# A change to a kernel

A Trainium2 kernel in raw Bass. Each change is traced through the code before it is run; then its result is given, and at the end why.

## The inputs

The reference program's inputs, by name, type and shape:

~~~text
x: float32 [6250, 128]
src: int32 [206250]
dst: int32 [206250]
L0_gnn_W1: float32 [128, 128]
L0_gnn_b1: float32 [128]
L0_gnn_W2: float32 [256, 128]
L0_gnn_b2: float32 [128]
L0_gnn_W3: float32 [128, 128]
L0_gnn_b3: float32 [128]
L1_gnn_we_dst: float32 [128]
L1_gnn_we_src: float32 [128]
L1_gnn_be: float32 []
L1_gnn_w_proj: float32 [128, 128]
L1_gnn_b_proj: float32 [128]
L1_gnn_w1: float32 [256, 128]
L1_gnn_b1: float32 [128]
L1_gnn_w2: float32 [128, 128]
L1_gnn_b2: float32 [128]
L1_gnn_gamma: float32 [128]
L1_gnn_beta: float32 [128]
~~~

## The kernel

This version passes the check below. Parts that the changes do not touch are left out, as marked.

~~~python
import concourse.bass as bass
from concourse import mybir
from contextlib import ExitStack
N = 6250
E = 206250
F = 128
T = 128
TILES = -(-E // T)
PASS = 52
PASSES = TILES // PASS
GT = 4
GROUPS = PASS // GT
SC = PASS // 2
HC = SC // 2
HALVES = 2 * PASSES
QG = -(-SC // GT)
AHEAD = 4
# ... lines 18 to 22 left out
COLS = TILES // ROWS
CH = 512
CHUNKS = N // CH
SB = CH // 128
STEPS = CHUNKS + 1
# ... lines 28 to 34 stand in the diff
SLOPE = 0.01
# ... lines 36 to 41 stand in the diff
          w1, bb1, w2, bb2, gamma, beta, out):
    fp32, bf16, i32 = mybir.dt.float32, mybir.dt.bfloat16, mybir.dt.int32
    ALU, ACT = mybir.AluOpType, mybir.ActivationFunctionType
    ds = bass.ds
    nc.disable_value_cache = True
    p_tab = nc.dram_tensor("p_tab", (NP, F), fp32, kind="Internal").ap()
    q_tab = nc.dram_tensor("q_tab", (NP, F), fp32, kind="Internal").ap()
    x1_tab = nc.dram_tensor("x1_tab", (NP, TAB), fp32, kind="Internal").ap()
    meta = nc.dram_tensor("meta", (5, TILES * T), bf16, kind="Internal").ap()
    ld_d = nc.dram_tensor("ld_d", (1, NP), fp32, kind="Internal").ap()
# ... lines 52 to 55 left out
    with ctx:
        def sb(name, shape, dt=fp32):
            return ctx.enter_context(nc.sbuf_tensor(name, shape, dt))
        def sem(name):
            return ctx.enter_context(nc.semaphore(name))
        iota_2 = sb("iota_2", [128, 128, 2])
        iota_w = iota_2[:, :, 0]
        ident, iota_n, ones = sb("ident", [128, 128]), sb("iota_n", [128, 128]), sb("ones", [128, 128])
        W1s, W2s, Wpq, W3s = sb("W1s", [128, 128]), sb("W2s", [128, 2, 128]), sb("Wpq", [128, 2, 128]), sb("W3s", [128, 128])
        wprojs, w1s, w2s = sb("wprojs", [128, 128]), sb("w1s", [128, 2, 128]), sb("w2s", [128, 128])
# ... lines 66 to 73 stand in the diff
        base = rows[64:65, :].bitcast(i32)
        blk = rows[32:33, :]
        res = rows[96:97, :]
        X = sb("X", [128, BLOCKS, TAB])
        accT = sb("accT", [128, NP])
        G = sb("G", [128, PASS, TAB])
        ZW = 21760
        Z = sb("Z", [128, ZW])
# ... lines 82 to 88 stand in the diff
            for s in shape:
                n *= s
            words = n if dt != bf16 else n // 2
            assert top[0] + words <= ZW
            part = Z[:, top[0]:top[0] + words]
            top[0] += words
            assert top[0] <= ZW, top[0]
            if dt != fp32:
                part = part.bitcast(dt)
            if len(shape) == 2:
                part = part.rearrange("p (a b) -> p a b", a=shape[0])
            if len(shape) == 3:
                part = part.rearrange("p (a b c) -> p a b c", a=shape[0], b=shape[1])
            return part
# ... lines 103 to 113 left out
        OH = [z([CH]) for _ in range(3)]
        M1 = [z([CH]) for _ in range(3)]
        S = [z([CH]) for _ in range(3)]
        STs = [z([CH]) for _ in range(3)]
        EOH = [z([GT, 128]) for _ in range(3)]
        top[0] = 0
        cacc = z([NP])
        H = cacc
        z2 = top[0]
        near = z([2, SC * T], bf16)
# ... lines 124 to 131 stand in the diff
        ldB = z([128])
        lw_b = EW[AHEAD - 1].rearrange("p a b -> p (a b)")[:, 0:LW]
        mts = [z([3, T], bf16) for _ in range(2)]
        fw, bk, mM, low, lg = (z([T]) for _ in range(5))
        dif, exd = z([T + 1]), z([T + 1])
        top[0] = z4
        LW3 = z([TILES, 3], bf16)
# ... lines 139 to 151 stand in the diff
        carry = sb("carry", [128, 1])
        evr = sb("evr", [128, 2, 2, SC])
        bank = [ctx.enter_context(nc.psum_tensor(f"bank{i}", [128, 512], fp32)) for i in range(8)]
        weights_in, first_in, src_in, dst_in, base_in = (sem(n) for n in ("weights_in", "first_in", "src_in", "dst_in", "base_in"))
        x_in = [sem(f"x_in{i}") for i in range(len(X_TURNS))]
        consts, pads, prep, ident_ok, wsub_ok = sem("consts"), sem("pads"), sem("prep"), sem("ident_ok"), sem("wsub_ok")
        wproj_ok = sem("wproj_ok")
        w1_tr, w1_cp, fold_mm, fold_ok = sem("w1_tr"), sem("w1_cp"), sem("fold_mm"), sem("fold_ok")
        xt_tr, xt_cp, pq_mm, pq_ev = (sem(n) for n in ("xt_tr", "xt_cp", "pq_mm", "pq_ev"))
        pq_out = [sem(f"pq_out{i}") for i in range(4)]
        meta_out, cont_out, list_tr, list_ev = sem("meta_out"), sem("cont_out"), sem("list_tr"), sem("list_ev")
        landed = [sem(f"landed{g}") for g in range(GROUPS)]
        win_in = [sem(f"win_in{g}") for g in range(GROUPS)]
# ... lines 165 to 173 stand in the diff
        rows_landed = [sem(f"rows_landed{i}") for i in range(4)]
        x1_back = sem("x1_back")
        ld_put, lw_ok, near_in = [sem(f"ld_put{i}") for i in range(2)], sem("lw_ok"), [sem(f"near_in{i}") for i in range(2)]
        sq2_a, oh2_ok, z_ld, z_mm, low_ok, lg_ok, sc_ok, last_tr, run_ok, run_tr, cr, dif_ok, exp_ok, ev_tr, ev_ok = (sem(n) for n in (
            "sq2_a", "oh2_ok", "z_ld", "z_mm", "low_ok", "lg_ok", "sc_ok", "last_tr", "run_ok", "run_tr", "cr", "dif_ok", "exp_ok", "ev_tr", "ev_ok"))
# ... lines 179 to 188 stand in the diff
                eng.wait_ge(s, n)
        def settle(eng, name):
            eng.sem_inc(turns[name], 1)
        def over(eng, full, stages, width=None, tail=None):
            lag = max(k for k, _ in stages)
            first = 4
            def step(h, p, static):
                for k, f in stages:
                    if static and not 0 <= h - k <= full:
                        continue
                    f(h - k, (p - k) % 2, tail if static and h - k == full else width)
            for h in range(first):
                step(h, h % 2, True)
            assert lag <= first and full % 2 == 0
            with eng.Fori(first // 2, full // 2) as i:
                step(i * 2, 0, False)
                step(i * 2 + 1, 1, False)
            for h in range(full, full + 1 + lag):
                step(h, h % 2, True)
        def in_turn(n, stages):
            for step in range(n + max(k for k, _ in stages)):
                for k, f in stages:
                    if 0 <= step - k < n:
                        f(step - k)
        def groups(stages):
            in_turn(K0, [(k, lambda n, f=f: f(n, n % GROUPS)) for k, f in stages])
# ... lines 215 to 219 left out
        def bases(engine, t, n):
            _, got = nc.values_load_multi_w_load_instructions(base[0:1, ds(t, n)], engines=(engine,), min_val=0, max_val=NP - 128,
                                                             skip_runtime_bounds_check_because="a destination is a node, so below N")
            return got
        def load_x(eng, turn):
            for h in X_TURNS[turn]:
                if h < CHUNKS:
                    eng.dma_start(X[:, h * SB:(h + 1) * SB, 0:F], x[h * CH:(h + 1) * CH, :].rearrange("(p b) f -> p b f", b=SB)).then_inc(x_in[turn], 16)
                else:
                    eng.dma_start(X[0:LP, SB * CHUNKS:BLOCKS, 0:F], x[CHUNKS * CH:N - LR, :].rearrange("(p b) f -> p b f", b=SB)).then_inc(x_in[turn], 16)
                    eng.dma_start(X[LP:LP + 1, SB * CHUNKS:SB * CHUNKS + LR, 0:F], x[N - LR:N, :].rearrange("(p b) f -> p b f", b=LR)).then_inc(x_in[turn], 16)
        def x_ready(eng, h):
            for turn, steps in enumerate(X_TURNS):
                if h in steps:
                    eng.wait_ge(x_in[turn], 16 * (len(steps) + (CHUNKS in steps)))
        def lists_out(eng, ks):
# ... lines 236 to 244 stand in the diff
            return a.rearrange("f (b q) -> f q b", b=SB)
        def places(s):
            return LWd[:, s, :].rearrange("p (j m) -> p j m", m=SP3 + 3)[:, :, 0:3]
        def tiles_of(c):
            return c * LW, min(TILES, (c + 1) * LW)
# ... lines 250 to 253 left out
        def _(sp):
# ... lines 255 to 277 left out
            def spread(i, half):
                a, b = ((0, 7), (7, GROUPS))[half]
                after(sp, scan_ok, (i - 1) * GROUPS + b)
                for k in range(2):
                    sp.dma_start(bc[:, k, a * CH:b * CH],
                                 meta[k:k + 1, ds(i * (PASS * T) + a * CH, (b - a) * CH)].broadcast_to([128, (b - a) * CH])).then_inc(bc_in[half], 16)
            for k in range(K0):
                i, g = divmod(k, GROUPS)
# ... lines 286 to 288 left out
                if k == GROUPS:
                    with nc.allow_non_contiguous_dma(reason="one number for each tile"):
# ... lines 291 to 308 stand in the diff
                sp.dma_start(near[:, s, :], meta[4:5, ds(q * (SC * T), SC * T)].broadcast_to([128, SC * T])).then_inc(near_in[s], 16)
                after(sp, dif_ok, q - 1)
                sp.dma_start(mts[s][0:SC], meta[1:4, ds(q * (SC * T), SC * T)].rearrange("k (t e) -> t k e", e=T)).then_inc(meta_in[s], 16)
# ... lines 312 to 314 left out
            for h in range(STEPS):
                sp.dma_start(X[:, h * SB:(h + 1) * SB, 0:F], x1_tab[h * CH:(h + 1) * CH, 0:F].rearrange("(p b) f -> p b f", b=SB)).then_inc(x1_back, 16)
            sp.wait_ge(sum_ok, TILES)
            sp.dma_start(den_d[:, :], cacc[127:128, 0:N]).then_inc(den_out, 16)
            sp.wait_ge(den_out, 16)
            sp.dma_start(dens[0:RP, :], den_d[0, :].rearrange("(p c) -> p c", p=RP)).then_inc(den_in, 16)
            sp.wait_ge(inv_ok, 1)
# ... lines 322 to 338 stand in the diff
            end = (COLS - 1) * whole
            nc.gpsimd.memset(ident[:, :], 0.0).then_inc(turns["pool"], 1)
            pool.wait_ge(turns["pool"], 1)
            nc.gpsimd.affine_select(out=ident[:, :], in_=ident[:, :], compare_op=ALU.not_equal, fill=1.0, base=0,
# ... lines 343 to 345 left out
            pool.dma_start(S0[0:ROWS - 1, COLS - 1, :], src[end:(TILES - 1) * T].rearrange("(p e) -> p e", e=T)).then_inc(src_in, 16)
# ... lines 347 to 371 left out
            for p in range(4):
                pool.wait_ge(pq_out[p], 32 * len(range(p, STEPS, 4)))
            def gather(to, of, t):
                return pool.indirect_dma_start(to, None, of, bass.IndirectOffsetOnAxis(ap=srcT[:, t:t + 1], axis=0))
            for k in range(PASSES * GROUPS):
                g = k % GROUPS
                after(pool, x_mm, k - GROUPS + 1)
                for j in range(GT):
                    gather(G[:, g * GT + j, 0:F], q_tab[:, :], k * GT + j).then_inc(landed[g], 16)
# ... lines 381 to 398 stand in the diff
                    gather(ring(q * SC + j), x1_tab[:, :], q * SC + j).then_inc(rows_landed[q % 4], 16)
        @block.scalar
        def _(act):
            for to, of in ((W1s[:, :], W1[:, :]), (W2s[:, :, :], W2.rearrange("(a k) n -> k a n", a=2)),
                           (brow[:, 0, :], b2.rearrange("(a n) -> a n", a=1).broadcast_to([128, 128]))):
                act.dma_start(to, of).then_inc(first_in, 16)
            with nc.allow_non_contiguous_dma(reason="a vector"):
                act.dma_start(B1, b1.rearrange("(n a) -> n a", a=1)).then_inc(first_in, 16)
# ... lines 407 to 422 left out
            in_turn(STEPS, [(0, x_evacs)])
            act.dma_start(W3s[:, :], W3[:, :]).then_inc(weights_in, 16)
            for to, of in ((wprojs[0:127, :], w_proj[1:128, :]),
                           (wprojs[127:128, :], b_proj.rearrange("(a n) -> a n", a=1)), (wproj0[:, :], w_proj[0:1, :].broadcast_to([128, 128])),
                           (w1s[:, :, :], w1.rearrange("(a k) n -> k a n", a=2)), (w2s[:, :], w2[:, :]),
                           (wsrc_row[:, :], we_src.rearrange("(a n) -> a n", a=1).broadcast_to([128, 128]))):
# ... lines 429 to 435 stand in the diff
            keep_list(endT, 2)
            act.wait_ge(prep, 6)
# ... lines 438 to 444 stand in the diff
                    act.wait_ge(bc_in[g // 7], k // GROUPS * 32 + 32)
                nc.scalar.activation(SQ[k % 3], bc[:, 0, g * CH:(g + 1) * CH], ACT.Square, bias=neg_p).then_inc(dist_ok, 1)
            def one_hot(k, g):
                act.wait_ge(dist_ok, k + 1)
                nc.scalar.activation(OH[k % 3], SQ[k % 3], ACT.Relu, bias=ones[:, 0:1], scale=-1.0).then_inc(oh_ok, 1)
            def relu(k, g):
# ... lines 451 to 453 left out
                nc.scalar.activation(M1[k % 3], bank[k % 2][:, :], ACT.Relu).then_inc(relu_ok, 1)
            def evac(k, g):
                if k + 3 >= K0:
                    act.wait_ge(o_mm, k - 2)
                act.wait_ge(s_tr, k + 1)
# ... lines 459 to 485 stand in the diff
                    act.wait_ge(near_in[s], (q - s) * 8 + 16)
                after(act, oh2_ok, i)
                nc.scalar.activation(SQ2, near[:, s, c * HC * T:(c + 1) * HC * T], ACT.Square, bias=neg_p).then_inc(sq2_a, 1)
            def near_hot(q, s, c):
                act.wait_ge(sq2_a, 2 * q + c + 1)
                after(act, z_ld, 2 * (q - 1) + c + 1)
                nc.scalar.activation(OH2[c], SQ2, ACT.Relu, bias=ones[:, 0:1], scale=-1.0).then_inc(oh2_ok, 1)
# ... lines 493 to 551 left out
            def relu1(c, p, w):
                act.wait_ge(h1_mm, c + 1)
                after(act, h2_mm, c - 1)
                nc.scalar.activation(h1[p][:, 0:w], bank[2 + p][:, 0:w], ACT.Relu, bias=BB1).then_inc(h1_ok, 1)
            def relu2(c, p, w):
                act.wait_ge(h2_mm, c + 1)
                settle(act, "act")
                nc.scalar.activation(H[:, ds(c * CH, w)], bank[4 + p][:, 0:w], ACT.Relu, bias=BB2).then_inc(h2_ok, 1)
            over(act, CHUNKS, [(0, spread_inv), (1, expo), (2, relu1), (3, relu2)], width=CH, tail=N - CHUNKS * CH)
# ... lines 561 to 573 stand in the diff
            pe.wait_ge(first_in, 64)
            nc.tensor.transpose(bank[6][:, 0:128], W1s[:, :], ident[:, :]).then_inc(w1_tr, 1)
# ... lines 576 to 578 left out
            nc.tensor.matmul(bank[6][:, 256:512], B1.broadcast_to([128, 128]), wpq, start=True, stop=True)
            nc.tensor.matmul(bank[7][:, 0:256], W1T, wpq, start=True, stop=True).then_inc(fold_mm, 1)
            def tr_x(h):
                x_ready(pe, h)
                after(pe, xt_cp, h - 1)
                for b in range(SB):
                    last = nc.tensor.transpose(bank[h % 2][:, b * 128:(b + 1) * 128], X[:, h * SB + b, 0:F], ident[:, :])
                last.then_inc(xt_tr, 1)
            def mm_pq(h):
# ... lines 588 to 591 left out
                for b in range(SB):
                    last = nc.tensor.matmul(bank[2 + h % 2 * 2 + b // 2][:, b % 2 * 256:(b % 2 + 1) * 256], xTs[h % 2][:, b * 128:(b + 1) * 128],
                                            Wf, start=True, stop=True)
                last.then_inc(pq_mm, 1)
            def tr_list(of, n, need):
                pe.wait_ge(prep, need)
                for c in range(COLS):
# ... lines 599 to 601 left out
                    nc.tensor.transpose(bank[6 + u % 2][:, c % 4 * ROWS:(c % 4 + 1) * ROWS], of[0:ROWS, c, :],
                                        ident[0:ROWS, 0:ROWS]).then_inc(list_tr, 1)
# ... lines 604 to 606 left out
                    tr_list(srcF, 0, 1)
            in_turn(STEPS, [(0, tr_x), (1, mm_pqs)])
# ... lines 609 to 615 stand in the diff
                pe.wait_ge(landed[g], i * 64 + 64)
                pe.wait_ge(win_in[g], i * 64 + 64)
                pe.wait_ge(oh_ok, k + 1)
                for j in range(GT):
                    o = bank[k % 2][:, j * 128:(j + 1) * 128]
                    nc.tensor.matmul(o, G[:, g * GT + j, 0:F], ident[:, :], start=True, stop=False, is_transpose=True)
                    last = nc.tensor.matmul(o, Pwin[:, g * GT + j, :], OH[k % 3][:, j * 128:(j + 1) * 128], start=False, stop=True)
                last.then_inc(x_mm, 1)
# ... lines 624 to 627 left out
            def tr_s(k, g):
# ... lines 629 to 631 left out
                for j in range(GT):
                    last = nc.tensor.transpose(bank[4 + k % 2][:, j * 128:(j + 1) * 128], S[k % 3][:, j * 128:(j + 1) * 128], ident[:, :])
                last.then_inc(s_tr, 1)
            def pick(k, g):
# ... lines 636 to 638 left out
                for j in range(GT):
                    last = nc.tensor.matmul(bank[6 + k % 2][:, j * 128:(j + 1) * 128], STs[k % 3][:, j * 128:(j + 1) * 128],
# ... lines 641 to 665 stand in the diff
                if c == 0:
                    pe.wait_ge(base_rows, 2)
                    pe.wait_ge(ldB_in, 16)
                    pe.wait_ge(x1t_ok, STEPS)
                after(pe, lw3_ok, c - 1)
                nc.tensor.matmul(blks[0:BLOCKS, 0:b - a], ones[32:33, 0:BLOCKS], blk[:, a:b], start=True, stop=True)
                nc.tensor.matmul(ress[:, 0:b - a], ones[96:97, :], res[:, a:b], start=True, stop=True).then_inc(blk_mm, 1)
            def pick_windows(c):
                a, b = tiles_of(c)
                _, _, low_w, high_w = chunk_banks(c)
# ... lines 676 to 678 left out
            def dst_logit(q, s, j):
# ... lines 680 to 683 left out
                done = nc.tensor.matmul(bank[4 + s][0:SP3, 0:T], LWd[:, s, j * SP3:(j + 1) * SP3], OH2[j // HC][:, j % HC * T:(j % HC + 1) * T],
# ... lines 685 to 707 left out
            def sums(n):
# ... lines 709 to 711 left out
                for j, t in enumerate(tiles_in(n)):
                    last = nc.tensor.matmul(bank[n % 4][:, j * 128:(j + 1) * 128], ring(t)[:, 1:F + 1], EW[n % (AHEAD + 1)][:, j, :], start=True, stop=True)
# ... lines 714 to 755 left out
            def mm_h1(c, p, w):
# ... lines 757 to 759 left out
                nc.tensor.matmul(bank[2 + p][:, 0:w], w1s[:, 1, :], accT[:, ds(c * CH, w)], start=False, stop=True).then_inc(h1_mm, 1)
            def mm_h2(c, p, w):
                pe.wait_ge(h1_ok, c + 1)
                after(pe, h2_ok, c - 1)
                nc.tensor.matmul(bank[4 + p][:, 0:w], w2s[:, :], h1[p][:, 0:w], start=True, stop=True).then_inc(h2_mm, 1)
            pe.wait_ge(sum_ok, TILES)
# ... lines 766 to 778 stand in the diff
            done = [0]
            def chain(ins):
                done[0] += 1
                ins.then_inc(turns["dve"], 1)
                dve.wait_ge(turns["dve"], done[0])
            R = slice(0, ROWS)
# ... lines 785 to 794 left out
            bias = brow[:, :, :].rearrange("p a n -> p (a n)")
# ... lines 796 to 835 left out
            def scan(k, g):
# ... lines 837 to 840 left out
            def ends(*tiles):
                def f(k, g):
                    for j in tiles:
                        made = v.tensor_scalar(EOH[k % 3][:, j, :], iota_w, endT[:, k * GT + j:k * GT + j + 1], None, ALU.is_equal)
                    if j == GT - 1:
                        made.then_inc(eoh_ok, 1)
                return f
            def add_up(j):
                def f(k, g):
                    if j == 0:
                        at[0] = bases(mybir.EngineType.DVE, k * GT, GT)
                        dve.wait_ge(o_mm, k + 1)
                    win = accT[:, ds(at[0][j], 128)]
# ... lines 854 to 910 stand in the diff
                dve.wait_ge(low_ok, q + 1)
# ... lines 912 to 916 left out
                v.tensor_tensor_scan(out=fw[0:SC, :], data0=starts, data1=lg[0:SC, :], initial=NEG, op0=ALU.add, op1=ALU.max).then_inc(sc_ok, 1)
                v.tensor_tensor_scan(out=bk[0:SC, ::-1], data0=finishes[:, ::-1], data1=lg[0:SC, ::-1], initial=NEG, op0=ALU.add, op1=ALU.max).then_inc(sc_ok, 1)
# ... lines 919 to 947 left out
            def split_windows(c):
                a, b = tiles_of(c)
                _, ress, low_w, high_w = (x[:, 0:b - a] for x in chunk_banks(c))
# ... lines 951 to 961 left out
            def weigh(n, j):
# ... lines 963 to 966 left out
                made = v.tensor_scalar(EW[n % (AHEAD + 1)][:, j, :], iota_w, relT[:, t:t + 1], evr[:, q % 2, 0, t % SC:t % SC + 1], ALU.is_equal, ALU.mult)
                if t + 1 == tiles_in(n).stop:
                    made.then_inc(ew_ok, 1)
            def sum_up(n, j, at):
# ... lines 971 to 973 left out
                win = cacc[:, ds(at, 128)]
                after(dve, sum_ok, t)
                v.scalar_tensor_tensor(out=win, in0=win, scalar=evr[:, n // QG % 2, 1, t % SC:t % SC + 1], in1=bank[n % 4][:, j * 128:(j + 1) * 128],
                                       op0=ALU.mult, op1=ALU.add).then_inc(sum_ok, 1)
# ... lines 978 to 984 stand in the diff
                for step in steps:
# ... lines 986 to 990 left out
            for n in range(HALVES * QG):
# ... lines 992 to 994 left out
                made = n + AHEAD
# ... lines 996 to 1016 left out
            def signs(c, p, w):
# ... lines 1018 to 1020 left out
                v.tensor_scalar(mn[p][:, 0:w], Y[p][:, 0:w], 0.0, None, ALU.min).then_inc(mm_ok, 1)
            def elu(c, p, w):
# ... lines 1023 to 1025 left out
                v.scalar_tensor_tensor(out=ctxb[p][:, 0:w], in0=ex[p][:, 0:w], scalar=-1.0, in1=mx[p][:, 0:w], op0=ALU.add, op1=ALU.add).then_inc(ctx_ok, 1)
            def col_stats(c, p, w):
# ... lines 1028 to 1034 stand in the diff
            over(dve, CHUNKS, [(0, ratio), (0, signs), (1, elu), (4, col_stats)], width=CH, tail=N - CHUNKS * CH)
            dve.wait_ge(bn_ok, CHUNKS + 1)
            v.bn_aggr(bnmv[:, :], bnst[:, :, :].rearrange("p a b -> p (a b)")).then_inc(aff_ok, 2)
            dve.wait_ge(aff_ok, 3)
            v.reciprocal(scl[:, :], scl[:, :]).then_inc(aff_ok, 1)
            dve.wait_ge(aff_ok, 4)
            v.tensor_tensor(scl[:, :], scl[:, :], GAM, ALU.mult).then_inc(aff_ok, 1)
            dve.wait_ge(aff_ok, 5)
# ... lines 1043 to 1057 stand in the diff
def kernel(**inputs):
    import numpy as _np
# ... lines 1060 to 1072 left out
~~~

## The check

Each version is built for the chip and then run in the instruction-level simulator with its race detector on. The run must end, and the outputs must be finite and agree with the reference within bounds. A version can fail by a data race, a semaphore race, a deadlock, NaN or inf, wrong values, a read of memory that it has not written, or a refusal by the build. The simulator fills memory that was never written with NaN and refuses most reads of bytes that still belong to an earlier tile. The race detector takes semaphore waits and drains, with what follows from them, as order. Queue order serves between TensorE's matmuls and transposes, except in the row-tile case below; on another engine it does not order a compute instruction's write after an earlier compute instruction's read, whatever the distance. It also counts as data races, when nothing orders them, two engines on one PSUM bank and 32-partition quadrant, reads included; two matmuls from different row tiles of one tiling mode into one bank and quadrant; and two Pool instructions in which different Q7 cores both read or both write the same 16 partitions, the cores being counted from each operand's start partition. A wait on an engine's compute instruction covers its earlier compute instructions. Most reads of SBUF or PSUM bytes last written under another tensor's name are refused, padding included.

## Change 1, to the kernel above

~~~diff
--- before.py
+++ after.py
@@ -28,7 +28,6 @@
 BLOCKS = SB * STEPS
 NP = BLOCKS * 128
 LP, LR = divmod(N - CHUNKS * CH, SB)
-EVEN, ODD = (STEPS + 1) // 2, STEPS // 2
 RP = 125
 TAB = 132
 EPS = 1e-5
@@ -36,6 +35,8 @@
 NEG = -1.0e38
 X_TURNS = ((0, 1), (2, 4), (6, 8, 10), (3, 5, 7), (9, 11, 12))
 K0 = PASSES * GROUPS
+BATCHES = ((0, 2), (3, 5), (6, 8), (9, 10), (11, 12))
+NBANKS, NSTG, NLAG = 6, 4, 4
 assert TILES == PASS * PASSES == ROWS * COLS and PASS == GT * GROUPS
 assert CHUNKS % 2 == 0 and LP > 0 and LR > 0 and N % RP == 0
 def build(nc, x, src, dst, W1, b1, W2, b2, W3, b3, we_dst, we_src, be, w_proj, b_proj,
@@ -66,8 +67,8 @@
         brow = sb("brow", [128, 2, 128])
         wsrc_row = sb("wsrc_row", [128, 128])
         wproj0 = sb("wproj0", [128, 128])
-        cols = sb("cols", [128, 10])
-        B1, B3, BB1, BB2, GAM, BET, WDST, BE, neg_p, pos_p = (cols[:, i:i + 1] for i in range(10))
+        cols = sb("cols", [128, 11])
+        B1, B3, BB1, BB2, GAM, BET, WDST, BE, neg_p, pos_p, WSRC = (cols[:, i:i + 1] for i in range(11))
         srcT, relT, endT = sb("srcT", [128, TILES], i32), sb("relT", [128, TILES]), sb("endT", [128, TILES])
         rows = sb("rows", [128, TILES])
         cont = rows[0:1, :]
@@ -82,7 +83,8 @@
         stats = sb("stats", [128, BLOCKS, 6])
         mean, var, rstd, nmr, tmp = (sb(n, [128, BLOCKS]) for n in ("mean", "var", "rstd", "nmr", "tmp"))
         bnst, bnmv = sb("bnst", [128, CHUNKS + 1, 6]), sb("bnmv", [128, 2])
-        scl, shf, eps = sb("scl", [128, 1]), sb("shf", [128, 1]), sb("eps", [128, 1])
+        scl, shf, eps, wsum = (sb(n, [128, 1]) for n in ("scl", "shf", "eps", "wsum"))
+        xw, lsd = sb("xw", [128, BLOCKS]), sb("lsd", [128, BLOCKS])
         top = [0]
         def z(shape, dt=fp32):
             n = 1
@@ -124,8 +126,8 @@
         SQ2 = z([HC * T], bf16)
         OH2 = [z([HC * T], bf16) for _ in range(2)]
         z4 = top[0]
-        nrm = [z([SB, 128]) for _ in range(2)]
-        lrows = [z([SB * 2, 128]) for _ in range(2)]
+        more_stg = [z([CH]) for _ in range(NSTG - 2)]
+        lrows = [z([CH]) for _ in range(2)]
         LWd = z([2, SC * (SP3 + 3)], bf16)
         z3 = [z([T]) for _ in range(2)]
         EW = [z([GT, 128]) for _ in range(AHEAD)]
@@ -139,13 +141,12 @@
         EW.append(z([GT, 128]))
         top[0] = z2
         rec, Y, mn, mx, ex, ctxb, h1 = ([z([CH]) for _ in range(2)] for _ in range(7))
-        outs = [z([SB, 128]) for _ in range(2)]
+        outs = [z([SB, 128]) for _ in range(2)] + [r.rearrange("p (a b) -> p a b", a=SB) for r in rec]
         inv = z([N])[0:1, :]
         contS = sb("contS", [128, COLS])
         dens = sb("dens", [128, N // RP])
-        stg = [sb(f"stg{i}", [128, CH]) for i in range(2)]
-        lrow = [lrows[p].rearrange("p a b -> p (a b)")[0:1, 0:CH] for p in range(2)]
-        lprod = [lrows[p][:, SB:2 * SB, :] for p in range(2)]
+        stg = [sb(f"stg{i}", [128, CH])[:, :] for i in range(2)] + more_stg
+        lrow = [lrows[p][0:1, :] for p in range(2)]
         run = sb("run", [128, 2, SC + 1])
         sel = sb("sel", [128, SC])
         hot0, hot1, lw_f = (endT[:, i * LW:(i + 1) * LW] for i in range(3))
@@ -165,9 +166,9 @@
         bc_in = [sem(f"bc_in{i}") for i in range(2)]
         dist_ok, oh_ok, x_mm, relu_ok, v_mm, scan_ok, s_tr, st_ok, eoh_ok, o_mm, acc_ok = (sem(n) for n in (
             "dist_ok", "oh_ok", "x_mm", "relu_ok", "v_mm", "scan_ok", "s_tr", "st_ok", "eoh_ok", "o_mm", "acc_ok"))
-        n1_st, n1_tr, n1_add, n1_bn, stat_ok, sq_ok = (sem(n) for n in ("n1_st", "n1_tr", "n1_add", "n1_bn", "stat_ok", "sq_ok"))
-        sc1_ok, nm_ok, lp_ok, ls_ok, cp_ok, n1_t2, x1t_ok, ld_mm, ldb_ok, tab_out = (sem(n) for n in (
-            "sc1_ok", "nm_ok", "lp_ok", "ls_ok", "cp_ok", "n1_t2", "x1t_ok", "ld_mm", "ldb_ok", "tab_out"))
+        n1_st, n1_tr, n1_dots, n1_bn, n1_var, n1_sq, n1_sc, n1_nm, xw_ok = (sem(n) for n in (
+            "n1_st", "n1_tr", "n1_dots", "n1_bn", "n1_var", "n1_sq", "n1_sc", "n1_nm", "xw_ok"))
+        ls_ok, n1_t2, x1t_ok, ld_mm, ldb_ok, tab_out = (sem(n) for n in ("ls_ok", "n1_t2", "x1t_ok", "ld_mm", "ldb_ok", "tab_out"))
         cleared = sem("cleared")
         z3_ok, ldB_in, base_rows, blk_mm, hot_ok, win_mm, lw3_ok = (sem(n) for n in ("z3_ok", "ldB_in", "base_rows", "blk_mm", "hot_ok", "win_mm", "lw3_ok"))
         meta_in = [sem(f"meta_in{i}") for i in range(2)]
@@ -179,10 +180,10 @@
         ew_ok, t_mm, sum_ok = sem("ew_ok"), sem("t_mm"), sem("sum_ok")
         y_ok, c_mm, mm_ok, ex_ok, ctx_ok, h1_mm, h1_ok, h2_mm, h2_ok, bn_ok = (sem(n) for n in (
             "y_ok", "c_mm", "mm_ok", "ex_ok", "ctx_ok", "h1_mm", "h1_ok", "h2_mm", "h2_ok", "bn_ok"))
-        aff_ok, n2_st, n2_tr, n2_add, n2_bn, stat2_ok, sq2_ok, sc2_ok, nm2_ok = (sem(n) for n in (
-            "aff_ok", "n2_st", "n2_tr", "n2_add", "n2_bn", "stat2_ok", "sq2_ok", "sc2_ok", "nm2_ok"))
+        aff_ok, n2_st, n2_tr, n2_bn, n2_var, n2_sq, n2_sc, n2_nm = (sem(n) for n in (
+            "aff_ok", "n2_st", "n2_tr", "n2_bn", "n2_var", "n2_sq", "n2_sc", "n2_nm"))
         den_out, den_in, inv_ok, rec_ok = (sem(n) for n in ("den_out", "den_in", "inv_ok", "rec_ok"))
-        out_done = [sem(f"out_done{i}") for i in range(2)]
+        out_done = [sem(f"out_done{i}") for i in range(4)]
         turns = {e: sem(f"turns_{e}") for e in ("pool", "act", "dve", "dve_waits", "pe", "sp")}
         def after(eng, s, n):
             if not isinstance(n, int) or n > 0:
@@ -236,9 +237,11 @@
             for k in ks:
                 eng.dma_start(meta[k, :].rearrange("(c p e) -> p c e", p=ROWS, e=T), metaS[0:ROWS, k]).then_inc(meta_out, 16)
         def step_of(h):
-            return X[:, ds(h * SB, SB), 0:F]
-        def block_of(h, b):
-            return X[:, ds(h * SB + b, 1), 0:F].rearrange("p a b -> p (a b)")
+            return X[:, h * SB:(h + 1) * SB, 0:F]
+        def blocks(a):
+            return a.rearrange("p (b f) -> p b f", b=SB)
+        def one_of(a, b):
+            return a.rearrange("f (q b) -> f b q", b=SB)[:, b, :]
         def in_order(a):
             return a.rearrange("f (q b) -> f q b", b=SB)
         def by_block(a):
@@ -291,18 +294,17 @@
                         sp.dma_start(cont_d[0, :].rearrange("(c p) -> p c", p=ROWS), contS[0:ROWS, :]).then_inc(cont_out, 16)
                     sp.wait_ge(cont_out, 16)
                     sp.dma_start(cont, cont_d[:, :]).then_inc(cont_out, 16)
-            def store_tab(h, p, w):
-                sp.wait_ge(cp_ok, h + 1)
+            def store_tab(h):
+                sp.wait_ge(n1_nm, h + 1)
                 sp.wait_ge(ls_ok, h + 1)
-                settle(sp, "sp")
-                sp.dma_start(x1_tab[ds(h * CH, CH), :].rearrange("(p b) f -> p b f", b=SB), X[:, ds(h * SB, SB), :]).then_inc(tab_out, 16)
-            def store_ld(h, p, w):
+                sp.dma_start(x1_tab[h * CH:(h + 1) * CH, :].rearrange("(p b) f -> p b f", b=SB), X[:, h * SB:(h + 1) * SB, :]).then_inc(tab_out, 16)
+            def store_ld(h):
                 sp.wait_ge(ldb_ok, h + 1)
-                settle(sp, "sp")
-                sp.dma_start(ld_d[:, ds(h * CH, CH)], lrow[p]).then_inc(ld_put[p], 16)
-            over(sp, CHUNKS, [(0, store_tab), (1, store_ld)])
-            sp.wait_ge(ld_put[0], 16 * EVEN)
-            sp.wait_ge(ld_put[1], 16 * ODD)
+                sp.dma_start(ld_d[:, h * CH:(h + 1) * CH], lrow[h % 2]).then_inc(ld_put[h % 2], 16)
+            in_turn(STEPS, [(0, store_tab)])
+            in_turn(STEPS, [(0, store_ld)])
+            for p in range(2):
+                sp.wait_ge(ld_put[p], 16 * len(range(p, STEPS, 2)))
             sp.dma_start(ldB[0:BLOCKS, :], ld_d[0, :].rearrange("(b p) -> b p", p=128)).then_inc(ldB_in, 16)
             def load_group(q, s):
                 after(sp, sq2_a, 2 * (q - 1))
@@ -322,17 +324,17 @@
             sp.dma_start(inv_d[0, :].rearrange("(p c) -> p c", p=RP), dens[0:RP, :]).then_inc(den_out, 16)
             sp.wait_ge(den_out, 32)
             sp.dma_start(inv, inv_d[:, :]).then_inc(den_in, 16)
-            def store_out(h, p, w):
-                sp.wait_ge(nm2_ok, h + 1)
-                settle(sp, "sp")
-                if w:
-                    sp.dma_start(out[CHUNKS * CH:N - LR, :].rearrange("(p b) f -> p b f", b=SB), outs[p][0:LP]).then_inc(out_done[p], 16)
-                    sp.dma_start(out[N - LR:N, :].rearrange("(p b) f -> p b f", b=LR), outs[p][LP:LP + 1, 0:LR, :]).then_inc(out_done[p], 16)
+            def store_out(h):
+                sp.wait_ge(n2_nm, h + 1)
+                o = h % 4
+                if h == CHUNKS:
+                    sp.dma_start(out[CHUNKS * CH:N - LR, :].rearrange("(p b) f -> p b f", b=SB), outs[o][0:LP]).then_inc(out_done[o], 16)
+                    sp.dma_start(out[N - LR:N, :].rearrange("(p b) f -> p b f", b=LR), outs[o][LP:LP + 1, 0:LR, :]).then_inc(out_done[o], 16)
                 else:
-                    sp.dma_start(out[ds(h * CH, CH), :].rearrange("(p b) f -> p b f", b=SB), outs[p]).then_inc(out_done[p], 16)
-            over(sp, CHUNKS, [(0, store_out)], tail=1)
-            sp.wait_ge(out_done[0], 16 * (EVEN + 1))
-            sp.wait_ge(out_done[1], 16 * ODD)
+                    sp.dma_start(out[h * CH:(h + 1) * CH, :].rearrange("(p b) f -> p b f", b=SB), outs[o]).then_inc(out_done[o], 16)
+            in_turn(STEPS, [(0, store_out)])
+            for o in range(4):
+                sp.wait_ge(out_done[o], 16 * (len(range(o, STEPS, 4)) + (o == CHUNKS % 4)))
         @block.gpsimd
         def _(pool):
             whole = ROWS * T
@@ -381,18 +383,12 @@
             pool.wait_ge(acc_ok, TILES)
             nc.gpsimd.memset(cacc, 0.0).then_inc(cleared, 1)
             nc.gpsimd.memset(LWd, 0.0).then_inc(cleared, 1)
-            def src_product(h, p, w):
-                pool.wait_ge(nm_ok, h + 1)
-                settle(pool, "pool")
-                after(pool, ls_ok, h - 1)
-                settle(pool, "pool")
-                nc.gpsimd.tensor_tensor(lprod[p], nrm[p], wsrc_row[:, :].unsqueeze(1).broadcast_to([128, SB, F]), ALU.mult).then_inc(lp_ok, 1)
-            pool.wait_ge(weights_in, 16 * 14)
-            over(pool, CHUNKS, [(0, src_product)])
             for g in range(GROUPS):
                 pool.wait_ge(landed[g], 64 * PASSES)
             pool.wait_ge(tab_out, 16 * STEPS)
             for q in range(PASSES * 2):
+                if q == 2:
+                    pool.wait_ge(n1_t2, STEPS)
                 for j in range(SC):
                     if j % GT == 0:
                         after(pool, t_mm, (q - 4) * QG + j // GT + 1)
@@ -429,7 +425,7 @@
                 act.dma_start(to, of).then_inc(weights_in, 16)
             with nc.allow_non_contiguous_dma(reason="a few vectors"):
                 for to, of in ((B3, b3), (BB1, bb1), (BB2, bb2), (GAM, gamma),
-                               (BET, beta), (WDST, we_dst)):
+                               (BET, beta), (WDST, we_dst), (WSRC, we_src)):
                     act.dma_start(to, of.rearrange("(n a) -> n a", a=1)).then_inc(weights_in, 16)
                 act.dma_start(BE, be.rearrange("(n a) -> n a", a=1).broadcast_to([128, 1])).then_inc(weights_in, 16)
             keep_list(relT, 1)
@@ -438,7 +434,7 @@
             lists_out(act, (2, 3))
             act.wait_ge(prep, 7)
             lists_out(act, (4,))
-            act.wait_ge(weights_in, 16 * 14)
+            act.wait_ge(weights_in, 16 * 15)
             act.wait_ge(consts, 10)
             def distance(k, g):
                 if g in (0, 7):
@@ -459,27 +455,33 @@
                 nc.scalar.copy(STs[k % 3], bank[4 + k % 2][:, :]).then_inc(st_ok, 1)
             groups([(0, distance), (0, one_hot), (1, relu), (4, evac)])
             act.wait_ge(acc_ok, TILES)
-            def bias_relu(h, p, w):
-                after(act, n1_tr, h - 1)
-                settle(act, "act")
-                nc.scalar.activation(by_block(stg[p][:, :]), in_order(accT[:, ds(h * CH, CH)]), ACT.Relu, bias=B3).then_inc(n1_st, 1)
-            over(act, CHUNKS, [(0, bias_relu)])
-            act.wait_ge(stat_ok, 1)
-            nc.scalar.activation(tmp[:, :], var[:, :], ACT.Sqrt, bias=eps[:, :]).then_inc(sq_ok, 1)
-            def keep(h, p, w):
-                act.wait_ge(nm_ok, h + 1)
-                settle(act, "act")
-                nc.scalar.copy(step_of(h), nrm[p]).then_inc(cp_ok, 1)
-            def keep_t(h, p, w):
+            def bias_relu(h):
+                after(act, n1_tr, h - NSTG + 1)
+                nc.scalar.activation(stg[h % NSTG], accT[:, h * CH:(h + 1) * CH], ACT.Relu, bias=B3).then_inc(n1_st, 1)
+            def norm_step(h, to, measured, rooted, scaled, done):
+                i, (a, z) = [(i, b) for i, b in enumerate(BATCHES) if b[0] <= h <= b[1]][0]
+                if h == a:
+                    c = slice(a * SB, (z + 1) * SB)
+                    act.wait_ge(measured, i + 1)
+                    nc.scalar.activation(tmp[:, c], var[:, c], ACT.Sqrt, bias=eps[:, :]).then_inc(rooted, 1)
+                    act.wait_ge(scaled, i + 1)
+                for b in range(SB):
+                    c = h * SB + b
+                    last = nc.scalar.activation(to[:, b, :], bank[h % NBANKS][:, b * 128:(b + 1) * 128], ACT.Identity, bias=nmr[:, c:c + 1], scale=rstd[:, c:c + 1])
+                last.then_inc(done, 1)
+            def norm_1(h):
+                norm_step(h, step_of(h), n1_var, n1_sq, n1_sc, n1_nm)
+            nc.scalar.activation(scl[:, :], eps[:, :], ACT.Sqrt)
+            in_turn(STEPS, [(0, bias_relu), (NLAG, norm_1)])
+            def keep_t(h):
                 act.wait_ge(n1_t2, h + 1)
-                settle(act, "act")
-                nc.scalar.copy(in_order(accT[:, ds(h * CH, CH)]), by_block(bank[2 + p][:, :])).then_inc(x1t_ok, 1)
-            def keep_ld(h, p, w):
+                nc.scalar.copy(in_order(accT[:, h * CH:(h + 1) * CH]), by_block(bank[6 + h % 2][:, :])).then_inc(x1t_ok, 1)
+            def keep_ld(h):
+                p = h % 2
                 act.wait_ge(ld_mm, h + 1)
                 after(act, ld_put[p], (h - p) * 8)
-                settle(act, "act")
                 nc.scalar.activation(lrow[p], bank[4 + p][0:1, :], ACT.Identity, bias=BE[0:1, :]).then_inc(ldb_ok, 1)
-            over(act, CHUNKS, [(0, keep), (0, keep_t), (1, keep_ld)])
+            in_turn(STEPS, [(0, keep_t), (1, keep_ld)])
             def near_square(q, s, c):
                 i = 2 * q + c
                 if c == 0:
@@ -561,13 +563,13 @@
             act.wait_ge(aff_ok, 2)
             nc.scalar.activation(scl[:, :], bnmv[:, 1:2], ACT.Sqrt, bias=eps[:, :]).then_inc(aff_ok, 1)
             act.wait_ge(aff_ok, 7)
-            def affine(h, p, w):
-                after(act, n2_tr, h - 1)
-                settle(act, "act")
-                nc.scalar.activation(by_block(stg[p][:, :]), in_order(H[:, ds(h * CH, CH)]), ACT.Identity, bias=shf[:, :], scale=scl[:, :]).then_inc(n2_st, 1)
-            over(act, CHUNKS, [(0, affine)])
-            act.wait_ge(stat2_ok, 1)
-            nc.scalar.activation(tmp[:, :], var[:, :], ACT.Sqrt, bias=eps[:, :]).then_inc(sq2_ok, 1)
+            def affine(h):
+                after(act, n2_tr, h - NSTG + 1)
+                nc.scalar.activation(stg[h % NSTG], H[:, h * CH:(h + 1) * CH], ACT.Identity, bias=shf[:, :], scale=scl[:, :]).then_inc(n2_st, 1)
+            def norm_2(h):
+                after(act, out_done[h % 4], 16 * (h // 4))
+                norm_step(h, outs[h % 4], n2_var, n2_sq, n2_sc, n2_nm)
+            in_turn(STEPS, [(0, affine), (NLAG, norm_2)])
         @block.tensor
         def _(pe):
             pe.wait_ge(ident_ok, 1)
@@ -609,7 +611,7 @@
             tr_list(rel, 1, 2)
             tr_list(relend, 2, 5)
             pe.wait_ge(pq_ev, 2 * STEPS)
-            pe.wait_ge(weights_in, 16 * 14)
+            pe.wait_ge(weights_in, 16 * 15)
             pe.wait_ge(consts, 10)
             def pre(k, g):
                 i = k // GROUPS
@@ -641,25 +643,34 @@
                                             EOH[k % 3][:, j, :], start=True, stop=True)
                 last.then_inc(o_mm, 1)
             groups([(0, pre), (1, mm3), (3, tr_s), (5, pick)])
-            def tr_1(h, p, w):
-                pe.wait_ge(n1_st, h + 1)
-                after(pe, n1_add, h - 1)
+            def sum_step(h, made, done, normed):
+                o = bank[h % NBANKS]
+                after(pe, normed, h - NBANKS + 1)
+                nc.tensor.matmul(blocks(o[:, :]), ident[:, :], step_of(h), start=True, stop=False)
+                pe.wait_ge(made, h + 1)
                 for b in range(SB):
-                    last = nc.tensor.transpose(bank[p][:, b * 128:(b + 1) * 128], stg[p][:, b * 128:(b + 1) * 128], ident[:, :])
+                    last = nc.tensor.matmul(o[:, b * 128:(b + 1) * 128], one_of(stg[h % NSTG], b), ident[:, :], start=False, stop=(b == SB - 1))
+                return last
+            def sum_1(h):
+                last = sum_step(h, n1_st, n1_tr, n1_nm)
+                after(pe, n1_dots, h - 1)
+                for b in range(SB):
+                    last = nc.tensor.matmul(bank[6 + h % 2][:, b:b + 1], one_of(stg[h % NSTG], b), WSRC, start=True, stop=True)
                 last.then_inc(n1_tr, 1)
-            over(pe, CHUNKS, [(0, tr_1)])
-            def tr_2(h, p, w):
-                pe.wait_ge(nm_ok, h + 1)
+            pe.wait_ge(acc_ok, TILES)
+            in_turn(STEPS, [(0, sum_1)])
+            def tr_2(h):
                 after(pe, x1t_ok, h - 1)
                 for b in range(SB):
-                    last = nc.tensor.transpose(bank[2 + p][:, b * 128:(b + 1) * 128], nrm[p][:, b, :], ident[:, :])
+                    last = nc.tensor.transpose(bank[6 + h % 2][:, b * 128:(b + 1) * 128], X[:, h * SB + b, 0:F], ident[:, :])
                 last.then_inc(n1_t2, 1)
-            def mm_ld(h, p, w):
+            def mm_ld(h):
                 pe.wait_ge(x1t_ok, h + 1)
                 after(pe, ldb_ok, h - 1)
-                settle(pe, "pe")
-                nc.tensor.matmul(bank[4 + p][0:1, :], WDST, accT[:, ds(h * CH, CH)], start=True, stop=True).then_inc(ld_mm, 1)
-            over(pe, CHUNKS, [(0, tr_2), (1, mm_ld)])
+                nc.tensor.matmul(bank[4 + h % 2][0:1, :], WDST, accT[:, h * CH:(h + 1) * CH], start=True, stop=True).then_inc(ld_mm, 1)
+            pe.wait_ge(n1_nm, STEPS)
+            pe.wait_ge(n1_dots, STEPS)
+            in_turn(STEPS, [(0, tr_2), (1, mm_ld)])
             def spread_base(c):
                 a, b = tiles_of(c)
                 blks, ress, _, _ = chunk_banks(c)
@@ -766,13 +777,11 @@
             pe.wait_ge(wproj_ok, 1)
             pe.wait_ge(den_in, 32)
             over(pe, CHUNKS, [(0, mm_c), (2, mm_h1), (3, mm_h2)], width=CH, tail=N - CHUNKS * CH)
-            def tr_3(h, p, w):
-                pe.wait_ge(n2_st, h + 1)
-                after(pe, n2_add, h - 1)
-                for b in range(SB):
-                    last = nc.tensor.transpose(bank[p][:, b * 128:(b + 1) * 128], stg[p][:, b * 128:(b + 1) * 128], ident[:, :])
-                last.then_inc(n2_tr, 1)
-            over(pe, CHUNKS, [(0, tr_3)])
+            def sum_2(h):
+                sum_step(h, n2_st, n2_tr, n2_nm).then_inc(n2_tr, 1)
+            pe.wait_ge(h2_ok, STEPS)
+            pe.wait_ge(x1_back, 16 * STEPS)
+            in_turn(STEPS, [(0, sum_2)])
         @block.vector
         def _(dve):
             v = nc.vector
@@ -854,57 +863,58 @@
                     after(dve, acc_ok, k * GT + j)
                     v.tensor_tensor(win, win, bank[6 + k % 2][:, j * 128:(j + 1) * 128], ALU.add).then_inc(acc_ok, 1)
                 return f
-            groups([(6, add_up(0)), (2, scan), (6, add_up(1)), (4, ends(0)), (6, add_up(2)), (4, ends(1)), (6, add_up(3)), (4, ends(2, 3))])
-            def add_to_x(sem_tr, sem_add):
-                def f(h, p, w):
-                    dve.wait_ge(sem_tr, h + 1)
-                    xs = step_of(h)
-                    v.tensor_tensor(xs, xs, bank[p][:, :].rearrange("p (b f) -> p b f", b=SB), ALU.add).then_inc(sem_add, 1)
-                return f
-            def row_stats(sem_add, sem_bn):
-                def f(h, p, w):
-                    dve.wait_ge(sem_add, h + 1)
-                    settle(dve, "dve_waits")
-                    for b in range(SB):
-                        v.bn_stats(stats[:, ds(h * SB + b, 1), :].rearrange("p a b -> p (a b)"), block_of(h, b)).then_inc(sem_bn, 1)
-                return f
-            def moments(sem_bn, ready):
-                dve.wait_ge(sem_bn, BLOCKS)
-                me, ve, mo, vo = (stats[:, :, k] for k in (1, 2, 4, 5))
-                chain(v.tensor_tensor(tmp[:, :], me, mo, ALU.subtract))
-                chain(v.tensor_tensor(mean[:, :], me, mo, ALU.add))
-                chain(v.tensor_tensor(var[:, :], ve, vo, ALU.add))
-                chain(v.tensor_tensor(tmp[:, :], tmp[:, :], tmp[:, :], ALU.mult))
-                chain(v.tensor_scalar(mean[:, :], mean[:, :], 0.5, None, ALU.mult))
-                chain(v.tensor_scalar(tmp[:, :], tmp[:, :], 0.25, None, ALU.mult))
-                v.scalar_tensor_tensor(out=var[:, :], in0=var[:, :], scalar=1.0 / F, in1=tmp[:, :], op0=ALU.mult, op1=ALU.add).then_inc(ready, 1)
-            def scales(sq):
-                dve.wait_ge(sq, 1)
-                chain(v.reciprocal(rstd[:, :], tmp[:, :]))
-                chain(v.scalar_tensor_tensor(out=nmr[:, :], in0=mean[:, :], scalar=-1.0, in1=rstd[:, :], op0=ALU.mult, op1=ALU.mult))
-            over(dve, CHUNKS, [(0, add_to_x(n1_tr, n1_add)), (1, row_stats(n1_add, n1_bn))])
-            moments(n1_bn, stat_ok)
-            scales(sq_ok)
-            def scale_step(done, scaled):
-                def f(h, p, w):
-                    after(dve, done, h - 1)
-                    v.tensor_tensor(stg[p][:, :].rearrange("p (b f) -> p b f", b=SB), step_of(h),
-                                    rstd[:, ds(h * SB, SB)].unsqueeze(2).broadcast_to([128, SB, F]), ALU.mult).then_inc(scaled, 1)
-                return f
-            def shifted(p, h, to):
-                return v.tensor_tensor(to, stg[p][:, :].rearrange("p (b f) -> p b f", b=SB),
-                                       nmr[:, ds(h * SB, SB)].unsqueeze(2).broadcast_to([128, SB, F]), ALU.add)
-            def shift_step(h, p, w):
-                dve.wait_ge(sc1_ok, h + 1)
-                after(dve, cp_ok, h - 1)
-                after(dve, n1_t2, h - 1)
-                after(dve, lp_ok, h - 1)
-                shifted(p, h, nrm[p]).then_inc(nm_ok, 1)
-            def src_logit(h, p, w):
-                dve.wait_ge(lp_ok, h + 1)
-                v.tensor_reduce(out=X[:, ds(h * SB, SB), F + 1:F + 2].rearrange("p a b -> p (a b)"), in_=lprod[p],
-                                axis=mybir.AxisListType.X, op=ALU.add).then_inc(ls_ok, 1)
-            over(dve, CHUNKS, [(0, scale_step(nm_ok, sc1_ok)), (1, shift_step), (3, src_logit)])
+            def x_product(k, g):
+                h, odd = divmod(k - 20, 2)
+                if 0 <= h < STEPS and not odd:
+                    if h == 0:
+                        dve.wait_ge(weights_in, 16 * 15)
+                        v.tensor_reduce(out=wsum[:, :], in_=wsrc_row[:, :], axis=mybir.AxisListType.X, op=ALU.add)
+                    v.tensor_tensor(blocks(stg[h % 2]), step_of(h), wsrc_row[:, :].unsqueeze(1).broadcast_to([128, SB, F]), ALU.mult).then_inc(xw_ok, 1)
+                if 0 <= h < STEPS and odd:
+                    dve.wait_ge(xw_ok, 2 * h + 1)
+                    v.tensor_reduce(out=xw[:, h * SB:(h + 1) * SB], in_=blocks(stg[h % 2]), axis=mybir.AxisListType.X, op=ALU.add).then_inc(xw_ok, 1)
+            groups([(0, x_product), (6, add_up(0)), (2, scan), (6, add_up(1)), (4, ends(0)), (6, add_up(2)), (4, ends(1)), (6, add_up(3)), (4, ends(2, 3))])
+            def row_stats(h, done):
+                for b in range(SB):
+                    made = v.bn_stats(stats[:, h * SB + b, :], bank[h % NBANKS][:, b * 128:(b + 1) * 128])
+                made.then_inc(done, 1)
+            def moments(i, counted, measured):
+                a, z = BATCHES[i]
+                c = slice(a * SB, (z + 1) * SB)
+                dve.wait_ge(counted, z + 1)
+                me, ve, mo, vo = (stats[:, c, k] for k in (1, 2, 4, 5))
+                v.tensor_tensor(mean[:, c], me, mo, ALU.add)
+                v.tensor_tensor(var[:, c], ve, vo, ALU.add)
+                chain(v.tensor_tensor(tmp[:, c], me, mo, ALU.subtract))
+                chain(v.scalar_tensor_tensor(out=tmp[:, c], in0=tmp[:, c], scalar=0.25, in1=tmp[:, c], op0=ALU.mult, op1=ALU.mult))
+                v.scalar_tensor_tensor(out=var[:, c], in0=var[:, c], scalar=1.0 / F, in1=tmp[:, c], op0=ALU.mult, op1=ALU.add).then_inc(measured, 1)
+            def scales(i, rooted, ready):
+                a, z = BATCHES[i]
+                c = slice(a * SB, (z + 1) * SB)
+                dve.wait_ge(rooted, i + 1)
+                chain(v.reciprocal(rstd[:, c], tmp[:, c]))
+                v.scalar_tensor_tensor(out=nmr[:, c], in0=mean[:, c], scalar=-0.5, in1=rstd[:, c], op0=ALU.mult, op1=ALU.mult).then_inc(ready, 1)
+                return c
+            def in_batches(stats_step, measure, scale):
+                for i, (a, z) in enumerate(BATCHES):
+                    for h in range(a, z + 1):
+                        stats_step(h)
+                        if h == a and i > 0:
+                            scale(i - 1)
+                    measure(i)
+                scale(len(BATCHES) - 1)
+            def stats_1(h):
+                dve.wait_ge(n1_tr, h + 1)
+                c = slice(h * SB, (h + 1) * SB)
+                v.tensor_tensor(lsd[:, c], bank[6 + h % 2][:, 0:SB], xw[:, c], ALU.add).then_inc(n1_dots, 1)
+                row_stats(h, n1_bn)
+            def src_logits(i):
+                c = scales(i, n1_sq, n1_sc)
+                chain(v.tensor_tensor(lsd[:, c], lsd[:, c], rstd[:, c], ALU.mult))
+                v.scalar_tensor_tensor(out=X[:, c, F + 1], in0=nmr[:, c], scalar=wsum[:, :], in1=lsd[:, c],
+                                       op0=ALU.mult, op1=ALU.add).then_inc(ls_ok, BATCHES[i][1] + 1 - BATCHES[i][0])
+            dve.wait_ge(xw_ok, 2 * STEPS)
+            in_batches(stats_1, lambda i: moments(i, n1_bn, n1_var), src_logits)
             def scans(q):
                 s = q % 2
                 starts, finishes = (mts[s][0:SC, k, :] for k in range(2))
@@ -978,7 +988,6 @@
             dve.wait_ge(ls_ok, STEPS)
             dve.wait_ge(cont_out, 32)
             dve.wait_ge(cleared, 3)
-            dve.wait_ge(cp_ok, STEPS)
             in_turn(LCH, [(0, hot_blocks), (0, split_windows)])
             steps = (scans, running_max, exponents)
             for q in range(2):
@@ -1028,7 +1037,7 @@
                 dve.wait_ge(h2_ok, c + 1)
                 settle(dve, "dve_waits")
                 v.bn_stats(bnst[:, ds(c, 1), :].rearrange("p a b -> p (a b)"), H[:, ds(c * CH, w)]).then_inc(bn_ok, 1)
-            dve.wait_ge(weights_in, 16 * 14)
+            dve.wait_ge(weights_in, 16 * 15)
             v.tensor_tensor(wprojs[0:127, :], wprojs[0:127, :], wproj0[0:127, :], ALU.subtract).then_inc(wproj_ok, 1)
             dve.wait_ge(den_in, 16)
             v.reciprocal(dens[0:RP, :], dens[0:RP, :]).then_inc(inv_ok, 1)
@@ -1043,15 +1052,10 @@
             v.scalar_tensor_tensor(out=shf[:, :], in0=bnmv[:, 0:1], scalar=-1.0, in1=scl[:, :], op0=ALU.mult, op1=ALU.mult).then_inc(aff_ok, 1)
             dve.wait_ge(aff_ok, 6)
             v.tensor_tensor(shf[:, :], shf[:, :], BET, ALU.add).then_inc(aff_ok, 1)
-            dve.wait_ge(x1_back, 16 * STEPS)
-            over(dve, CHUNKS, [(0, add_to_x(n2_tr, n2_add)), (1, row_stats(n2_add, n2_bn))])
-            moments(n2_bn, stat2_ok)
-            scales(sq2_ok)
-            def finish(h, p, w):
-                dve.wait_ge(sc2_ok, h + 1)
-                after(dve, out_done[p], (h - p) * 8)
-                shifted(p, h, outs[p]).then_inc(nm2_ok, 1)
-            over(dve, CHUNKS, [(0, scale_step(nm2_ok, sc2_ok)), (1, finish)])
+            def stats_2(h):
+                dve.wait_ge(n2_tr, h + 1)
+                row_stats(h, n2_bn)
+            in_batches(stats_2, lambda i: moments(i, n2_bn, n2_var), lambda i: scales(i, n2_sq, n2_sc))
 _INS = ['x', 'src', 'dst', 'L0_gnn_W1', 'L0_gnn_b1', 'L0_gnn_W2', 'L0_gnn_b2', 'L0_gnn_W3', 'L0_gnn_b3',
         'L1_gnn_we_dst', 'L1_gnn_we_src', 'L1_gnn_be', 'L1_gnn_w_proj', 'L1_gnn_b_proj', 'L1_gnn_w1', 'L1_gnn_b1',
         'L1_gnn_w2', 'L1_gnn_b2', 'L1_gnn_gamma', 'L1_gnn_beta']
~~~

### Trace

1. The diff, in order.
 - Constants: EVEN/ODD go; BATCHES, NBANKS=6, NSTG=4 and NLAG=4 come.
 - `cols` widens to 11 with WSRC; `wsum`, `xw` and `lsd` are new.
 - Z layout: `nrm` gives way to `more_stg`, and `lrows` shrinks from `[SB * 2, 128]` to `[CH]`. `outs` gains two views of `rec`; `stg` becomes four entries.
 - Semaphores are renamed for both norms; `out_done` becomes four.
 - SP: `store_tab`, `store_ld` and `store_out` are unrolled.
 - Pool: `src_product` goes; a wait on `n1_t2` comes at q == 2.
 - ACT: a WSRC load, `bias_relu`/`norm_1`, `keep_t`/`keep_ld`, `affine`/`norm_2`.
 - PE: `sum_1`, `tr_2`, `mm_ld`, `sum_2` on banks 0 to 7.
 - DVE: `x_product`, batched moments, `src_logits`; the wait on `cp_ok` goes.

2. weights_in. The visible DMAs are W3s (1), the tuple of six, the vectors (now seven) and BE: 15. The printed waits say `16 * 15`. The count agrees.

3. `x_product`. At k=20, `wsum` and the product into stg[0] are written (xw_ok 1); at k=21 the wait for 1 precedes the reduce (2). Product h=2 rewrites stg[0], which reduce 0 read. Reduce 1 waited for 3, which covers reduce 0. The last reduce is at k=45 of 403, and ACT writes stg[0] only after `acc_ok` 1612. X was loaded before the PE transposes that the pass rests on. It closes.

4. `sum_step`. For h=0, ident times X[:, 0:4, 0:128] opens bank 0 with start=True over 512 columns. Four matmuls with `start=False` then add columns q*4+b of stg, transposed. The has_written bits were set by the first matmul, and no other start=True touches that bank, since the dots go to bank 6+h%2. For h=6 the bank is reused after n1_nm 1, which follows DVE's statistics of step 0. Dots at h=2 wait for n1_dots 1. The PSUM page of the Trainium skill makes start a clearing of the whole bank's bits, and nothing is harmed here.

5. Could the batches deadlock? At in_turn step 4, ACT issues `bias_relu(4)` (n1_tr 1), then `norm_1(0)`: n1_var 1 needs steps 0 to 2, and n1_sc 1 needs DVE to pass stats 3, whose stage is already issued. `norm_1(3)` at step 7 needs stats 6; sum 6 needs n1_nm 1, held. `norm_1(6)` needs stats 9; sum 9 needs n1_nm 4, with 6 held. `norm_1(9)` needs stats 11, needing 6 with 9 held. The last batch needs stats 12, needing 7 with 11 held. There is no cycle.

6. Arithmetic. mean holds me+mo, and nmr uses -0.5. tmp becomes 0.25·(me−mo)², and var becomes (ve+vo)/128 plus it. The logit is rstd·(x·w + s·w) + nmr·wsum, which equals the old sum. ls_ok gains 3+3+3+2+2 = 13. The scalars and slices are legal, and each DVE read after a write has a chain or counter wait.

7. X as table and transpose source. `tr_2` waits n1_nm 13. `store_tab` waits n1_nm and ls_ok. Pool waits tab_out and, at q == 2, n1_t2 13. SP's reload follows ldb_ok 13, whose mm_ld(12) follows tr_2(12). It closes on these lines.

8. Z layout by words. N=6250, CHUNKS=12, STEPS=13, BLOCKS=52, NP=6656. cacc fills 0–6656, so z2=6656. near takes 2·26·128/2=3328, SQ2 832, OH2 1664, so z4 = 12480. In the last phase rec begins at 6656, ctxb at 11776, h1 at 12800 and outs at 13824. more_stg (12480–13504) lies over ctxb and h1, dead once `aff_ok` reaches 7. The rec views start at 6656, past H. The final phase closes.

9. What else starts at z4? `top[0] = z4` is followed by `LW3 = z([TILES, 3], bf16)`. TILES = 1612, so it takes 4836 bf16 = 2418 words: 12480–14898. Before the change, nrm (1024) and lrows (2·1024) stood there, ending at 15552, so LW3 fitted inside dead buffers and LWd began past it. After the change, more_stg takes 1024 and lrows 2·512, so LWd begins at 14528. Does LW3 then run into LWd? 14898 − 14528 = 370 words, that is 740 bf16 elements, on the same partitions. The total stays within ZW, so no assert catches it.

10. Are both live together? LWd holds slots of SC·(SP3+3) elements; SP3 is defined in unprinted lines, but `places(s)` takes three columns out of each SP3+3, a block-diagonal layout. Everything else has to stay zero, which is why Pool does `nc.gpsimd.memset(LWd, 0.0)`. DVE waits `dve.wait_ge(cleared, 3)` and only then runs `in_turn(LCH, [(0, hot_blocks), (0, split_windows)])`, whose lw3_ok semaphore names LW3 as what it fills. So the split lands after the clearing. The tail of LW3, elements 4096 on (tiles 1365 to 1611), goes over the first 740 elements of slot 0.

11. Consequence. `dst_logit` uses `LWd[:, s, j * SP3:(j + 1) * SP3]` as stationary operand into bank[4+s][0:SP3]. For s=0 and small j, columns that ought to be zero hold split logits of late tiles, so rows of other tiles receive stray terms. Conversely, entries put at `places(0)` overwrite the late tiles' parts of LW3 before their groups come. The lines that copy LW3 into LWd are left out, but the overlap and the lost zeros do not depend on them.

12. Would it stop earlier as something else? All of it is one tensor Z, so no foreign-name read arises. Split writes follow the memset by `cleared`, and PE reads LWd after DVE's work, so order exists; the values are ordinary finite numbers. The exponentials are taken after a running maximum, so inf is not expected. A race between copies into LWd and late reads of LW3 is possible, but hangs on unprinted waits.

13. Forecast. The norm pipeline, its banks and counters close. The shrunken lrows lets LW3 overlie 370 words of LWd on every schedule. Half the groups use slot 0, so their attention logits, and so the output, should come out finite but wrong. A data race is the second possibility.

Verdict before the run: it gives wrong values (chance of passing: 6 in 100).

### Result

The version failed with a data race.

~~~text
RaceCondition: Single-core race (core 0)
WRITE(Z) without proper synchronization with prior op WRITE(Z) which is Activation instruction #1761, but this WRITE is only synchronized with Activation instructions through #1760.
Prior Instruction I-26402 : ACT TensorCopy wait:S[lw3_ok]>=1 out=[dt.bfloat16@Z_set+29056:[[43520, 128], [81, 26], [1, 3]]] in=[dt.bfloat16@Z_set+24960:[[43520, 128], [1, 78]]]  update:S[lw_ok]++1
Current Instruction I-66929 : DVE TensorCopy wait:S[turns_dve]>=48 out=[dt.bfloat16@Z_set+28704:[[43520, 128], [3, 364]]] in=[dt.float32@endT_set+832:[[1612, 128], [1, 364]]]  update:S[turns_dve]++1
~~~

## Trying a fix

Steps 9 to 11 found the overlap. DVE instruction I-66929 writes bf16 elements 28704 to 29795 of `Z`, the last chunk of `LW3`; ACT instruction I-26402, after `lw3_ok` 1, wrote slot 0 of `LWd` from 29056. `EW.append(z([GT, 128]))` then takes words 14898 to 15409, again over `LWd`, so both need room.

~~~diff
--- before.py
+++ after.py
@@ -129,4 +129,5 @@
         more_stg = [z([CH]) for _ in range(NSTG - 2)]
         lrows = [z([CH]) for _ in range(2)]
+        top[0] = max(top[0], z4 + TILES * 3 // 2 + GT * 128)
         LWd = z([2, SC * (SP3 + 3)], bf16)
         z3 = [z([T]) for _ in range(2)]
~~~

`LWd` now starts at word 15410, where `LW3` (2418 words) and the fifth `EW` buffer (512) end. The phase, with `SP3` 78 as the message's strides suggest, ends at word 21230, inside `ZW` 21760. The buffers left under `LW3` are `more_stg` and `lrows`, whose uses precede `ldB_in`. The remaining risk is a fault in the new norm passes, of which the second lies beyond the reported race; their counters look closed, so a pass is likely. Chance of passing: 85 in 100.

The patched version passed the check.

The pass confirms that moving `LWd` cures the fault; no run tested the room for `EW` alone, and no chip ran the patched version. It gives up 882 words of `Z`, and no part of the change. Two statements need correcting. I-66929 has `[3, 364]`: every third element, 28704 to 29793. Nor do all uses of `more_stg` precede `ldB_in`: `affine` writes `stg[h % NSTG]` again, after `aff_ok` 7.

## Why change 1 failed

The rule comes from the message: two writes of one place need order. The copy's wait covers the first chunk of splits only, and nothing orders it with the last. Before the change `LWd` began at word 15552, beyond `LW3` and the fifth `EW` buffer, so no such order was needed. A chip would be harmed too, by the code: whichever write lands last, either `LW3` or `LWd` loses data (not run).

The trace in hindsight. Steps 9 and 10 found the overlap and its 370 words correctly; the forecast went wrong in step 12. "PE reads LWd after DVE's work, so order exists" has a printed wait, on `cleared`, for the memset only; no printed line orders the PE reads after the last split. The step also weighed the copies into `LWd`, which ACT makes, only against late reads of `LW3`, not against late splits that write it. The printed `after(pe, lw3_ok, c - 1)` shows that `lw3_ok` counts chunks, and the first half needs 26 tiles only. No printed DVE line makes a split wait for a copy. A data race, which step 13 left second, was the failure, but between a copy and a late write of `LW3`, not the late read that step 12 named.

Step 9 also stopped at `LW3` and missed the next allocation, the fifth `EW` buffer, which `weigh` writes throughout the groups. The patched version has neither overlap. The counts in steps 2 to 5 hold on recount.

To carry over. When a buffer in a hand-laid arena changes size or place, recompute the start of each later buffer and compare it with every allocation made after each reset of the offset. Where two live buffers overlap, list every engine that reads or writes either one, and look for an order between each write and the other accesses, before forecasting wrong values.
